# A change to a kernel

A Trainium2 kernel in raw Bass. Each change is traced through the code before it is run; then its result is given, and at the end why.

## The inputs

From the reference program:

~~~python
kernel_name = 'mk_flamingo_gated_d1_seqx_r4_4faa87'
~~~

The reference program's inputs, by name, type and shape:

~~~text
x: float32 [8, 512, 256]
ctx_1024: float32 [8, 512, 256]
g_xattn: float32 [1]
g_ffn: float32 [1]
L0_xattn_wq: float32 [256, 256]
L0_xattn_bq: float32 [256]
L0_xattn_wk: float32 [256, 256]
L0_xattn_bk: float32 [256]
L0_xattn_wv: float32 [256, 256]
L0_xattn_bv: float32 [256]
L0_xattn_wo: float32 [256, 256]
L0_xattn_bo: float32 [256]
L0_xattn_pos_bias: float32 [512, 512]
L0_xattn_gamma: float32 [256]
L0_xattn_beta: float32 [256]
L0_xattn_w1: float32 [256, 1024]
L0_xattn_b1: float32 [1024]
L0_xattn_w2: float32 [1024, 256]
L0_xattn_b2: float32 [256]
L0_ffn_W_r: float32 [256, 256]
L0_ffn_W_k: float32 [256, 256]
L0_ffn_W_v: float32 [256, 256]
L0_ffn_mu_r: float32 [256]
L0_ffn_mu_k: float32 [256]
~~~

## The kernel

This version passes the check below. Parts that the changes do not touch are left out, as marked.

~~~python
from contextlib import ExitStack
import concourse.bass as bass
from concourse import mybir
F32 = mybir.dt.float32
F32R = mybir.dt.float32r
ALU = mybir.AluOpType
ACT = mybir.ActivationFunctionType
AX_X = mybir.AxisListType.X
P = 128
BATCH = 8
T = 512
D = 256
# ... lines 13 to 15 left out
TT = T // P
DC = D // P
HC = H // P
NQ = HC // 2
PAIR = 1024
HD = 6
WIN = 2 * P
# ... lines 23 to 34 left out
def flamingo_gated_block(nc, A_x, A_ctx, A_vec, A_rows, A_far, A_pos, A_wk, A_wq, A_wv, A_wo,
                         A_w1, A_w2, A_fk, A_fr, A_fv, out):
    ctx = ExitStack()
    with ctx:
        def sb(name, cols, dt=F32):
            return ctx.enter_context(nc.sbuf_tensor(name, [P, cols], dt))[:, :]
        def sem(name):
            return ctx.enter_context(nc.semaphore(name))
# ... lines 43 to 58 left out
        ew_hi = sb("ew_hi", TT * WIN, F32R)
        ew_lo = sb("ew_lo", TT * WIN, F32R)
# ... lines 61 to 87 left out
        x_in = sb("x_in", TT * D)
# ... lines 89 to 92 left out
        xr_hi, xr_lo = hid_hi[0], hid_lo[0]
# ... lines 94 to 96 left out
        KINDS = ("head", "mid", "ff", "fin")
# ... lines 98 to 105 left out
        ps = ctx.enter_context(nc.psum_tensor("ps", [P, 4 * PAIR], F32))
        def bank(pair, b=0, n=512):
            o = pair * PAIR + 512 * b
            return ps[:, o:o + n]
# ... lines 110 to 132 left out
        norm_done = {k: sem(f"norm_{k}_done") for k in ("head", "mid", "fin")}
        emb_bo_done, ff_sum_done = sem("emb_bo_done"), sem("ff_sum_done")
        a_scaled_done, a_rows_done = sem("a_scaled_done"), sem("a_rows_done")
        emb_done, emb_turned, emb_hi_done, emb_lo_done = (sem("emb_done"), sem("emb_turned"), sem("emb_hi_done"),
                                                          sem("emb_lo_done"))
# ... lines 138 to 142 left out
        den_done, num_done, den_read, recip_done = sem("den_done"), sem("num_done"), sem("den_read"), sem("recip_done")
# ... lines 144 to 148 left out
        beta_w1_done, b1_done = sem("beta_w1_done"), sem("b1_done")
        w1_done, hid_shifted, neg_b1_done = sem("w1_done"), sem("hid_shifted"), sem("neg_b1_done")
        hid_hi_done, hid_lo_done, w2_done, ff_half_done = (sem("hid_hi_done"), sem("hid_lo_done"), sem("w2_done"),
                                                           sem("ff_half_done"))
        x_beta_done, scaled_done, x1_done = sem("x_beta_done"), sem("scaled_done"), sem("x1_done")
        fin_turned, xn_t_done, delta_done = sem("fin_turned"), sem("xn_t_done"), sem("delta_done")
        xk_done, xr_done = sem("xk_done"), sem("xr_done")
        xk_hi_done, xk_lo_done, xr_hi_done, xr_lo_done = (sem("xk_hi_done"), sem("xk_lo_done"), sem("xr_hi_done"),
                                                              sem("xr_lo_done"))
        fk_done, fr_done, fv_done = sem("fk_done"), sem("fr_done"), sem("fv_done")
# ... lines 159 to 165 stand in the diff
        def most(count, top):
            return min(count, top) if isinstance(count, int) else count
        def has(n):
            return not isinstance(n, int) or 0 <= n < BATCH
        def f32(ap):
            return ap.bitcast(F32)
        def tile(ap, a, n=D):
            return ap[:, a * n:(a + 1) * n]
        def low(eng, dst, src, hi, ready, count, done):
            eng.wait_ge(ready, count)
            eng.tensor_tensor(dst, src, f32(hi), ALU.subtract).then_inc(done, 1)
# ... lines 177 to 183 stand in the diff
        def y_low(eng, n):
            low(eng, y_lo, y, y_hi, y_hi_done, n + 1, y_lo_done)
        def sq_low(eng, n):
            low(eng, sq_lo, xk, sq_hi, sq_hi_done, n + 1, sq_lo_done)
        def make_emb(eng, n, p):
            eng.wait_ge(ctx_landed, 16 * (n + 1))
            eng.wait_ge(norm_done["head"], TT * (n + 1))
            eng.tensor_tensor(emb[p], x_in, emb[p], ALU.add).then_inc(emb_done, 1)
        def is_last(n):
            return isinstance(n, int) and n == BATCH - 1
        def delta_of(eng, n):
            after(eng, out_stored, 16 * n)
            for c in range(DC):
                o = c * (T + 1)
                eng.wait_ge(xn_t_done, DC * n + c + 1)
                eng.tensor_tensor(tile(out_sb, c, T), xn_t[:, o + 1:o + 1 + T], xn_t[:, o:o + T],
                                  ALU.subtract).then_inc(delta_done, 1)
        def hid_of(n, q):
            if is_last(n) and q >= 2:
                return (hid[q % 2],) + ((emb_hi, emb_lo) if q == 2 else (ek_hi, ek_lo))
            return hid[q % 2], hid_hi[q % 2], hid_lo[q % 2]
        def hid_free(eng, n, q):
            if is_last(n) and q >= 2:
                eng.wait_ge(*((v_done, BATCH) if q == 2 else (wo_done, BATCH)))
# ... lines 208 to 214 stand in the diff
            return half(ap, h)[:, D * c:D * (c + 1)]
        def xn_half(h, shift):
            return xn_t.rearrange("p (c t) -> p c t", c=DC)[:, :, 2 * P * h + shift:2 * P * (h + 1) + shift]
        last_delta_t, last_xk_t, last_xr_t, last_y = hid[0], hid[1], gate_q, y
        def x1_of(n):
            return emb[BATCH % 2] if is_last(n) else x1
        def run_steps(eng, step):
            for n in range(1, BATCH):
                step(n, n % 2)
        def ew_window(j):
# ... lines 225 to 247 left out
        def _(sp):
            def batch_dma(sb_tile, dram, n):
                return sb_tile.rearrange("p (b a d) -> p b a d", b=1, a=TT), rows_of(dram, n)
            def load_x(n):
                after(sp, emb_done, n)
                sp.dma_start(*batch_dma(x_in, A_x, n)).then_inc(x_landed, 16)
# ... lines 254 to 257 left out
            def load_again(n):
                after(sp, x1_done, TT * n)
# ... lines 260 to 283 left out
            def step(i, p):
                if has(i - 1):
                    load_again(i - 1)
                if has(i + 2):
                    load_x(i + 2)
                    load_ctx(i + 2, p)
                if has(i - 2):
# ... lines 291 to 294 left out
            for h in range(2):
                sp.wait_ge(out_done, BATCH + h)
                sp.dma_start(rows_of(out, BATCH - 1)[:, :, 2 * h:2 * h + 2],
                             half(last_y, h).rearrange("p (b a d) -> p b a d", b=1, a=2)).then_inc(out_stored, 16)
            sp.wait_ge(out_stored, 16 * (BATCH + 1))
        @block.gpsimd
        def _(pool):
            def stats(kind, n):
# ... lines 303 to 306 left out
                pool.tensor_tensor(nm[kind], mvs[:, 0], minus_one, ALU.mult).then_inc(ve_done[kind], 1)
                pool.wait_ge(ve_done[kind], 2 * (n + 1))
                if kind == "ff":
                    after(pool, x1_done, TT * n)
# ... lines 311 to 314 left out
                pool.tensor_tensor(nmr[kind], nm[kind], rs[kind], ALU.mult).then_inc(nmr_done[kind], 1)
# ... lines 316 to 321 left out
            def scale_a(n, p):
# ... lines 323 to 325 left out
                with_row(a_rows[p], norm, gamma_rows, ALU.mult, a_scaled_done)
# ... lines 327 to 329 left out
            def unit_low(u):
                pool.wait_ge(w_hi_done, u + 1)
                pool.tensor_tensor(w_lo[u], stage[UNIT_STAGE[u]], f32(w_hi[u]), ALU.subtract).then_inc(w_lo_done[u], 1)
# ... lines 333 to 350 left out
            stats("head", 0)
# ... lines 352 to 362 left out
            for a in range(TT):
                v = tile(far_in, TT + a, FAR)
                pool.tensor_scalar(v, v, c_col[:, a:a + 1], None, ALU.mult).then_inc(far_masked, 1)
            stats("head", 1)
# ... lines 367 to 369 left out
            low(pool, emb_lo, xk, emb_hi, emb_raw_done, 1, emb_lo_done)
# ... lines 371 to 375 left out
            stats("head", 2)
            make_emb(pool, 2, 0)
            pool.wait_ge(dve_const, 4)
            def step(i, p):
                a, b, d, e = i - 2, i - 1, i + 1, i + 2
                ev_low(i)
                if has(a):
# ... lines 383 to 385 left out
                if has(d):
                    emb_plus_bo(d, 1 - p)
                y_low(pool, i)
                if has(e):
                    stats("head", e)
                if has(a):
                    sq_low(pool, a)
# ... lines 393 to 396 left out
                if is_last(i):
                    finish_a(i, p)
                if has(e):
# ... lines 400 to 403 left out
            def last_stats(kind, h):
# ... lines 405 to 408 left out
                pool.tensor_tensor(ve[kind][:, cols], mvs[:, 1][:, cols], eps_col[:, cols], ALU.add).then_inc(ve_done[kind], 1)
                if kind == "fin":
                    pool.tensor_tensor(nm[kind][:, cols], mvs[:, 0][:, cols], minus_one[:, cols], ALU.mult
                                       ).then_inc(ve_done[kind], 1)
                pool.wait_ge(ve_done[kind], 2 * (BATCH - 1) + (h + 1) * (2 if kind == "fin" else 1))
                pool.wait_ge(*((norm_done["fin"], TT * (BATCH - 1)) if kind == "fin" else (x1_done, TT * (BATCH - 1))))
                pool.tensor_tensor(rs[kind][:, cols], ve[kind][:, cols], minus_half[:, cols], ALU.pow
                                   ).then_inc(rs_done[kind], 1)
                if kind == "fin":
# ... lines 418 to 440 stand in the diff
        def _(dve):
            def row_stats(kind, n, src, between=None):
                after(dve, mv_done[kind], TT * n)
                for a in range(TT):
                    dve.bn_stats(tile(st[kind], a, HD), tile(src, a)).then_inc(st_done[kind], 1)
                if between is not None:
                    between()
                dve.wait_ge(st_done[kind], TT * (n + 1))
                after(dve, ve_done[kind], 2 * n)
# ... lines 450 to 454 left out
            def head_stats(n):
                dve.wait_ge(x_landed, 16 * (n + 1))
                row_stats("head", n, x_in)
            def emb_low(n):
                dve.wait_ge(emb_hi_done, n + 1)
                dve.tensor_tensor(emb_lo, pair(0), f32(emb_hi), ALU.subtract).then_inc(emb_lo_done, 1)
            def key_max(n, src=1):
# ... lines 462 to 467 left out
                for c in range(DC):
                    bk = vec[:, C_BK + c:C_BK + c + 1]
                    dve.tensor_scalar(kbias[:, c:c + 1], neg_kmax[:, c:c + 1], bk, bk, ALU.subtract, ALU.add
# ... lines 471 to 495 left out
            def keys_low(n):
                dve.wait_ge(ek_hi_done, n + 1)
                dve.tensor_tensor(ek_lo, pair(0), f32(ek_hi), ALU.subtract).then_inc(ek_lo_done, 1)
            def weigh_values(n):
                dve.wait_ge(val_done, n + 1)
                dve.tensor_tensor(val, pair(0), val, ALU.mult).then_inc(ev_done, 1)
            def unit_low(u):
# ... lines 503 to 505 left out
                if u in W1_UNITS:
                    k = u - W1_UNITS[0]
                    dve.scalar_tensor_tensor(out=lo, in0=raw, scalar=vec[:, C_GAMMA + k:C_GAMMA + k + 1], in1=hi,
                                             op0=ALU.mult, op1=ALU.subtract).then_inc(w_lo_done[u], 1)
                else:
                    dve.tensor_tensor(lo, raw, hi, ALU.subtract).then_inc(w_lo_done[u], 1)
            def sums_low(n, part):
                dve.wait_ge(sums_hi_done, 2 * n + part + 1)
                r = sums_r[part]
                dve.tensor_tensor(r[64:FAR], bank(2, part, D)[64:FAR], f32(r)[64:FAR], ALU.subtract).then_inc(sums_lo_done, 1)
            def recip(n, c):
# ... lines 517 to 520 left out
                dve.scalar_tensor_tensor(out=tile(y, c, T), in0=tile(gate_q, c, T), scalar=1.0, in1=bank(1, c),
                                         op0=ALU.add, op1=ALU.mult).then_inc(den_read, 1)
                dve.wait_ge(den_read, DC * n + c + 1)
                dve.reciprocal(tile(y, c, T), tile(y, c, T)).then_inc(recip_done, 1)
            def make_y(n):
                for c in range(DC):
                    dve.wait_ge(num_done, DC * n + c + 1)
                    dve.wait_ge(recip_done, DC * n + c + 1)
                    dve.tensor_tensor(tile(y, c, T), bank(2, c), tile(y, c, T), ALU.mult).then_inc(y_done, 1)
            def scale_ff(n):
# ... lines 531 to 535 left out
                for a in range(TT):
                    dve.scalar_tensor_tensor(out=tile(x1_of(n), a), in0=tile(res, a), scalar=mv["ff"][:, 2 * a:2 * a + 1],
                                             in1=gamma_t, op0=ALU.subtract, op1=ALU.mult).then_inc(scaled_done, 1)
            def finish_x1(n):
                dve.wait_ge(rs_done["ff"], n + 1)
                dve.wait_ge(x_beta_done, n + 1)
                for a in range(TT):
                    dve.wait_ge(scaled_done, TT * n + a + 1)
                    dve.scalar_tensor_tensor(out=tile(x1_of(n), a), in0=tile(x1_of(n), a), scalar=rs["ff"][:, a:a + 1],
                                             in1=tile(x_beta, a), op0=ALU.mult, op1=ALU.add).then_inc(x1_done, 1)
            def ff_sum(n, p):
                after(dve, norm_done["mid"], most(TT * (n + 2), TT * BATCH))
                dve.wait_ge(a_rows_done, n + 1)
                for h in range(2):
                    dve.wait_ge(*((ff_half_done, n + 1) if h == 0 else (w2_done, NQ * (n + 1))))
# ... lines 551 to 555 left out
            def fin_stats(n):
                dve.wait_ge(x1_done, TT * (n + 1))
                row_stats("fin", n, x1_of(n))
            def normalise_tiles(kind, src, tiles):
                dst = x_in if kind == "head" else norm
                for a in tiles:
                    dve.tensor_scalar(tile(dst, a), tile(src, a), rs[kind][:, a:a + 1], nmr[kind][:, a:a + 1],
                                      ALU.mult, ALU.add).then_inc(norm_done[kind], 1)
# ... lines 564 to 567 left out
            def normalise_fin(n):
                dve.wait_ge(mid_turned, most(n + 2, BATCH))
                dve.wait_ge(a_scaled_done, most(n + 2, BATCH))
                dve.wait_ge(nmr_done["fin"], n + 1)
                normalise_tiles("fin", x1_of(n), range(FIN_DVE))
            def mixed(n, dst, mu, done, chunks):
                for c in chunks:
                    dve.wait_ge(delta_done, DC * n + c + 1)
                    dve.scalar_tensor_tensor(out=tile(dst, c, T), in0=tile(out_sb, c, T), scalar=vec[:, mu + c:mu + c + 1],
                                             in1=xn_t[:, c * (T + 1):c * (T + 1) + T], op0=ALU.mult, op1=ALU.add
# ... lines 578 to 580 left out
            def mix_r(n, chunks=range(DC)):
                mixed(n, xr, C_MUR, xr_done, chunks)
            def square(n):
                dve.wait_ge(relu_k_done, n + 1)
                dve.tensor_tensor(xk, xk, pair(0), ALU.mult).then_inc(sq_done, 1)
            def gate_ffn(n):
                dve.wait_ge(fv_done, n + 1)
                dve.wait_ge(tanh_r_done, n + 1)
                dve.scalar_tensor_tensor(out=out_sb, in0=xr, scalar=1.0, in1=pair(0), op0=ALU.add, op1=ALU.mult
                                         ).then_inc(gated_done, 1)
            def make_out(n):
                dve.wait_ge(gated_done, n + 1)
                dve.scalar_tensor_tensor(out=out_sb, in0=out_sb, scalar=gates[:, 1:2], in1=x1, op0=ALU.mult, op1=ALU.add
# ... lines 594 to 616 left out
            def a_low(n):
                dve.wait_ge(a_hi_done, DC * (n + 1))
                dve.tensor_tensor(a_lo, pair(2), f32(a_hi), ALU.subtract).then_inc(a_lo_done, 1)
            def make_b1():
# ... lines 621 to 623 left out
                dve.tensor_scalar(neg_b1, b1, -1.0, None, ALU.mult).then_inc(neg_b1_done, 1)
            def hidden_low(n, q):
                j = NQ * n + q
                shifted, _, lo = hid_of(n, q)
                hid_free(dve, n, q)
                for b in range(2):
                    m = 2 * q + b
                    dve.wait_ge(hid_shifted, 2 * j + b + 1)
                    dve.scalar_tensor_tensor(out=tile(lo, b, T), in0=bank(relu_pair(n, q), b), scalar=neg_b1[:, m:m + 1],
                                             in1=tile(shifted, b, T), op0=ALU.max, op1=ALU.subtract
                                             ).then_inc(hid_lo_done, 1)
# ... lines 635 to 638 left out
            dve.wait_ge(nmr_done["head"], 1)
            normalise_tiles("head", x_in, range(TT - FIRST_DVE, TT))
            dve.wait_ge(ctx_landed, 16)
            dve.wait_ge(norm_done["head"], TT)
            for h in range(2):
                v = tile(emb[0], h, 2 * D)
                dve.tensor_tensor(v, tile(x_in, h, 2 * D), v, ALU.add
# ... lines 646 to 657 left out
            for j in range(TT):
                dve.wait_ge(ew_hi_done, j // 2 * 2 + 2)
                dve.tensor_tensor(band(ew_lo, j), ew_window(j), f32(band(ew_hi, j)), ALU.subtract
# ... lines 661 to 663 left out
            dve.tensor_tensor(far_c[32:64], bank(1, 1)[32:64], f32(far_c)[32:64], ALU.subtract).then_inc(far_lo_done, 1)
# ... lines 665 to 667 left out
            unit_low(2)
            sums_low(0, 1)
            recip(0, 1)
            make_y(0)
            y_low(dve, 0)
            first_attention_sum()
            key_max(1)
            normalise_mid(0)
            make_b1()
            unit_low(3)
# ... lines 678 to 685 stand in the diff
            dve.wait_ge(dve_const, 2)
            dve.tensor_scalar(beta_t, beta_t, gates[:, 0:1], None, ALU.mult).then_inc(dve_const, 1)
            dve.tensor_scalar(gates[:, 1:2], gates[:, 2:3], 0.5, None, ALU.mult).then_inc(dve_const, 1)
            keys_low(1)
            weigh_values(1)
            hidden_low(0, 1)
            dve.wait_ge(dve_const, 4)
            def step(i, p):
                a, b, d, e = i - 2, i - 1, i + 1, i + 2
                sums_low(i, 0)
                recip(i, 0)
                sums_low(i, 1)
                if has(a):
                    mix_k(a)
                if has(d):
                    emb_low(d)
                recip(i, 1)
                if has(a):
                    mix_r(a)
                make_y(i)
                if has(a):
                    square(a)
                if has(d):
# ... lines 709 to 712 left out
                if has(e):
                    head_stats(e)
                hidden_low(b, 2)
                if has(d):
                    sum_keys(d)
                attention_sum(i, p)
                hidden_low(b, 3)
                if has(a):
                    gate_ffn(a)
                normalise_mid(i)
                if has(a):
# ... lines 724 to 729 left out
                hidden_low(i, 0)
                hidden_low(i, 1)
                normalise_fin(b)
                if has(d):
# ... lines 734 to 738 left out
            def last_sum(h):
# ... lines 740 to 742 left out
                dve.tensor_tensor(half(res, h), bank(3, h), half(a_rows[b % 2], h), ALU.add).then_inc(ff_sum_done, 1)
# ... lines 744 to 756 left out
            def last_fin_stats(h):
                dve.wait_ge(x1_done, TT * b + 2 * h + 2)
                last_row_stats("fin", h, x1_of(b))
            def last_scale(h):
                dve.wait_ge(mv_done["ff"], TT * (BATCH - 1) + 2 * h + 2)
                dve.wait_ge(res_done, b)
                for t in (2 * h, 2 * h + 1):
                    dve.scalar_tensor_tensor(out=tile(x1_of(b), t), in0=tile(res, t), scalar=mv["ff"][:, 2 * t:2 * t + 1],
                                             in1=gamma_t, op0=ALU.subtract, op1=ALU.mult).then_inc(scaled_done, 1)
            def last_finish(h):
                dve.wait_ge(rs_done["ff"], BATCH + h)
                dve.wait_ge(x_beta_done, BATCH)
                for t in (2 * h, 2 * h + 1):
                    dve.wait_ge(scaled_done, TT * b + t + 1)
                    dve.scalar_tensor_tensor(out=tile(x1_of(b), t), in0=tile(x1_of(b), t), scalar=rs["ff"][:, t:t + 1],
                                             in1=tile(x_beta, t), op0=ALU.mult, op1=ALU.add).then_inc(x1_done, 1)
            def last_normalise(h):
                dve.wait_ge(mid_turned, BATCH)
                dve.wait_ge(a_scaled_done, BATCH)
                dve.wait_ge(fin_turned, DC * b)
                dve.wait_ge(nmr_done["fin"], BATCH + h)
                t = 2 * h + 1
                dve.tensor_scalar(tile(norm, t), tile(x1_of(b), t), rs["fin"][:, t:t + 1], nmr["fin"][:, t:t + 1],
                                  ALU.mult, ALU.add).then_inc(last_norm_dve, 1)
            def last_difference(h):
                dve.wait_ge(xn_t_done, DC * (BATCH - 1) + h + 1)
                dve.wait_ge(hid_lo_done, 2 * NQ * BATCH)
                dve.tensor_tensor(half(last_delta_t, h).rearrange("p (c t) -> p c t", c=DC), xn_half(h, 1), xn_half(h, 0),
                                  ALU.subtract).then_inc(delta_done, 1)
            def last_mix(dst, mu, h, done):
                dve.wait_ge(delta_done, DC * (BATCH - 1) + h + 1)
                for c in range(DC):
                    dve.scalar_tensor_tensor(out=chunk(dst, h, c), in0=chunk(last_delta_t, h, c),
                                             scalar=vec[:, mu + c:mu + c + 1], in1=xn_half(h, 0)[:, c], op0=ALU.mult, op1=ALU.add
                                             ).then_inc(done, 1)
            def last_mix_k(h):
                last_mix(last_xk_t, C_MUK, h, xk_done)
            def last_mix_r(h):
                dve.wait_ge(den_read, DC * BATCH)
                last_mix(last_xr_t, C_MUR, h, xr_done)
            def last_xk_low(h):
# ... lines 798 to 803 stand in the diff
                dve.scalar_tensor_tensor(out=half(last_y, h), in0=half(last_y, h), scalar=1.0, in1=bank(3, h),
                                         op0=ALU.add, op1=ALU.mult).then_inc(gated_done, 1)
            def last_out(h):
                dve.wait_ge(gated_done, BATCH + h)
                dve.scalar_tensor_tensor(out=half(last_y, h), in0=half(last_y, h), scalar=gates[:, 1:2],
                                         in1=half(x1_of(b), h), op0=ALU.mult, op1=ALU.add).then_inc(out_done, 1)
            hidden_low(b, 2)
# ... lines 811 to 841 stand in the diff
            for h in range(2):
                last_gate(h)
                last_out(h)
        @block.scalar
        def _(act):
            def normalise_tile(kind, src, a):
                act.activation(tile(x_in if kind == "head" else norm, a), tile(src, a), ACT.Identity, bias=nmr[kind][:, a:a + 1],
                               scale=rs[kind][:, a:a + 1]).then_inc(norm_done[kind], 1)
            def normalise(kind, n, src):
                if kind == "head":
                    after(act, emb_done, n)
                elif kind == "mid":
                    after(act, fin_turned, DC * (n - 1))
                else:
                    act.wait_ge(mid_turned, most(n + 2, BATCH))
                    act.wait_ge(a_scaled_done, most(n + 2, BATCH))
                act.wait_ge(nmr_done[kind], n + 1)
                for a in range(FIN_DVE if kind == "fin" else 0, TT - FIRST_DVE if kind == "mid" else TT):
                    normalise_tile(kind, src, a)
# ... lines 861 to 877 left out
            def exp_q(n, src=1):
                act.wait_ge(q_done, n + 1)
                after(act, den_read, DC * n)
# ... lines 881 to 896 left out
            def turned_copy(n):
                after(act, xr_done, DC * n)
                for c in range(DC):
                    o = c * (T + 1) + 1
                    act.wait_ge(fin_turned, DC * n + c + 1)
                    act.activation(xn_t[:, o:o + T], bank(2, c), ACT.Copy).then_inc(xn_t_done, 1)
            def mixed_high(n):
                for c in range(DC):
                    act.wait_ge(xk_done, DC * n + c + 1)
# ... lines 906 to 913 stand in the diff
                act.wait_ge(xk_lo_done, n + 1)
                act.activation(xk, pair(0), ACT.Relu).then_inc(relu_k_done, 1)
            def tanh_r(n):
                act.wait_ge(fr_done, n + 1)
                act.activation(xr, pair(2), ACT.Tanh, scale=0.5).then_inc(tanh_r_done, 1)
            def square_high(n):
                act.wait_ge(sq_done, n + 1)
                act.wait_ge(num_done, most(DC * (n + 3), DC * BATCH))
                act.activation(sq_hi, xk, ACT.Copy).then_inc(sq_hi_done, 1)
# ... lines 923 to 925 left out
            def a_high(n):
                after(act, w1_done, NQ * n)
# ... lines 928 to 930 left out
            def hidden_high(n, q):
                j = NQ * n + q
# ... lines 933 to 954 left out
            act.wait_ge(nmr_done["head"], 1)
            for a in range(TT - FIRST_DVE):
                normalise_tile("head", x_in, a)
# ... lines 958 to 975 left out
            for j in range(TT):
                act.wait_ge(pos_turned, j // 2 + 1)
                act.activation(band(ew_hi, j), ew_window(j), ACT.Copy).then_inc(ew_hi_done, 1)
# ... lines 979 to 982 left out
            normalise("head", 1, x_in)
# ... lines 984 to 993 left out
            normalise("mid", 0, res)
# ... lines 995 to 998 left out
            normalise("head", 2, x_in)
# ... lines 1000 to 1003 left out
            def step(i, p):
                a, b, d, e = i - 2, i - 1, i + 1, i + 2
                if has(d):
# ... lines 1007 to 1011 left out
                    unit_high(7)
                if has(a):
                    mixed_high(a)
                    mixed_r_high(a)
                    relu_k(a)
                y_high(i)
                if has(a):
                    square_high(a)
                    tanh_r(a)
# ... lines 1021 to 1029 stand in the diff
                    exp_q(d)
                hidden_high(i, 0)
                hidden_high(i, 1)
                normalise("fin", b, x1)
                if has(d):
                    ek_high(d)
                if not is_last(i):
                    turned_copy(b)
                if has(d):
                    sums_high(d, 0)
# ... lines 1040 to 1042 left out
            def last_normalise(h):
                act.wait_ge(mid_turned, BATCH)
                act.wait_ge(a_scaled_done, BATCH)
                act.wait_ge(fin_turned, DC * b)
                act.wait_ge(nmr_done["fin"], BATCH + h)
                t = 2 * h
                act.activation(tile(norm, t), tile(x1_of(b), t), ACT.Identity, bias=nmr["fin"][:, t:t + 1],
                               scale=rs["fin"][:, t:t + 1]).then_inc(norm_done["fin"], 1)
# ... lines 1051 to 1054 left out
            def last_xk_high(h):
                act.wait_ge(fk_done, b)
                act.wait_ge(xk_done, DC * (b + h + 1))
                act.activation(half(xk_hi, h), half(last_xk_t, h), ACT.Copy).then_inc(xk_hi_done, 1)
            def last_xr_high(h):
                act.wait_ge(ff_half_done, BATCH + 1)
                act.wait_ge(xr_done, DC * (b + h + 1))
                act.activation(half(xr_hi, h), half(last_xr_t, h), ACT.Copy).then_inc(xr_hi_done, 1)
            def last_relu_k(h):
                act.wait_ge(fk_done, BATCH + h)
                act.wait_ge(xk_lo_done, BATCH + h)
# ... lines 1066 to 1072 stand in the diff
                act.wait_ge(fr_done, BATCH + h)
                act.activation(half(last_y, h), bank(2, h), ACT.Tanh, scale=0.5).then_inc(tanh_r_done, 1)
            hidden_high(b, 2)
            hidden_high(b, 3)
# ... lines 1077 to 1099 stand in the diff
                return pe.matmul(o, s, m, start=start, stop=stop, skip_group_check=True)
            def turn(dst, src, done, by_chunk=False):
                for c in range(DC):
                    for a in range(TT):
                        last = pe.transpose(bank(dst, c)[:, a * P:(a + 1) * P],
                                            src[:, D * a + c * P:D * a + (c + 1) * P], ident)
                    if by_chunk or c == DC - 1:
                        last.then_inc(done, 1)
            def turn_back(dst, src, done):
                for a in range(TT):
# ... lines 1110 to 1163 left out
            def relus_read(count):
                after(pe, hid_lo_done, 2 * count)
# ... lines 1166 to 1169 left out
            def keys(n, dst=1):
                pe.wait_ge(emb_hi_done, n + 1)
                if dst == 1:
                    after(pe, den_read, DC * n)
                channels_out(dst, unit(0, 0), emb_hi, emb_lo, emb_lo_done, n + 1, k_done)
            def queries(n, dst=1, keys_in=1):
                if keys_in != 1:
                    pe.wait_ge(den_read, DC * n)
                elif dst == 1:
                    pe.wait_ge(ek_done, DC * (n + 1))
                    relus_read(NQ * (n - 1))
                channels_out(dst, unit(0, 1), emb_hi, emb_lo, emb_lo_done, n + 1, q_done)
            def values(n, dst=1, between=None):
                if dst == 1:
                    pe.wait_ge(exp_q_done, DC * (n + 1))
                rows_out(dst, unit(1, 0), emb_hi, emb_lo, emb_lo_done, n + 1, v_done, None, between, between is not None)
            def turn_keys(n):
                pe.wait_ge(emb_lo_done, n + 1)
                relus_read(NQ * (n - 1) + 1)
# ... lines 1189 to 1195 left out
            def weigh(n, part, dst, hi, lo, lo_ready, done, between=None, ahead=None):
                near(dst, 0, hi, (ew_hi, ew_lo), True)
                if part == 0:
                    pe.wait_ge(lo_ready, n + 1)
                    near(dst, 0, lo, (ew_hi,))
                    after(pe, xn_t_done, DC * (n - 1))
                    relus_read(NQ * (n - 1) + 2)
# ... lines 1203 to 1215 left out
                if part == 1:
                    near(dst, 0, lo, (ew_hi,))
# ... lines 1218 to 1220 left out
                near(dst, 1, hi, (ew_hi, ew_lo), True)
                near(dst, 1, lo, (ew_hi,))
# ... lines 1223 to 1226 left out
            def weigh_first():
# ... lines 1228 to 1233 left out
                for c in range(DC):
                    near(1, c, ek_hi, (ew_hi, ew_lo), True)
# ... lines 1236 to 1238 left out
                    near(1, c, ek_lo, (ew_hi,))
# ... lines 1240 to 1246 left out
            def channels_and_beta(dst, w, m, done):
# ... lines 1248 to 1256 left out
                pe.wait_ge(emb_lo_done, 2)
# ... lines 1258 to 1262 left out
            def hidden(n, q, hi_count=None):
                for k in range(DC):
                    if hi_count is not None:
                        pe.wait_ge(a_hi_done, hi_count + k + 1)
                    for b in range(2):
                        m = 2 * q + b
                        for w in (w_hi, w_lo):
                            mm(bank(relu_pair(n, q), b), w[2 + k][:, m * P:(m + 1) * P], tile(a_hi, k, T), k == 0 and w is w_hi, False)
                pe.wait_ge(a_lo_done, n + 1)
                for b in range(2):
                    m = 2 * q + b
                    for k in range(DC):
                        last = mm(bank(relu_pair(n, q), b), w_hi[2 + k][:, m * P:(m + 1) * P], tile(a_lo, k, T), False, k == DC - 1)
                last.then_inc(w1_done, 1)
            def add_hidden(n, q):
                _, hi, lo = hid_of(n, q)
                def add(part, act_part, a, last_part):
                    for b in range(2):
                        m = 2 * q + b
                        s = act_part[:, T * b + a * P:T * b + (a + 1) * P]
                        for w in part:
                            o = mm(tile(pair(3), a), s, tile(w[4 + m // 4], m % 4),
                                   q == 0 and a % 2 == 0 and b == 0 and part is hi_lo and w is w_hi,
                                   last_part and q == NQ - 1 and a % 2 == 1 and b == 1)
                    return o
                hi_lo, hi_only = (w_hi, w_lo), (w_hi,)
                if q == 0:
                    after(pe, ff_sum_done, DC * n)
                pe.wait_ge(hid_hi_done, 2 * (NQ * n + q + 1))
                for a in range(TT):
                    add(hi_lo, hi, a, False)
                pe.wait_ge(hid_lo_done, 2 * (NQ * n + q + 1))
                for a in range(TT):
                    last = add(hi_only, lo, a, True)
                    if q == NQ - 1 and a == TT // 2 - 1:
                        last.then_inc(ff_half_done, 1)
                last.then_inc(w2_done, 1)
            def turn_fin(n):
                pe.wait_ge(norm_done["fin"], TT * (n + 1))
                relus_read(most(NQ * (n + 1) + 2, NQ * BATCH))
                turn(2, norm, fin_turned, by_chunk=True)
            def ffn_k(n):
                pe.wait_ge(emb_lo_done, most(n + 4, BATCH))
                channels_out(0, unit(6, 0), xk_hi, xk_lo, xk_lo_done, n + 1, fk_done, xk_hi_done, DC * n)
            def ffn_r(n):
                pe.wait_ge(y_done, most(DC * (n + 3), DC * BATCH))
                pe.wait_ge(xn_t_done, DC * (n + 1))
                pe.wait_ge(xr_hi_done, n + 1)
                hi, lo = xr_split(n)
# ... lines 1312 to 1318 stand in the diff
                    mm(bank(3, 1)[:, 0:P], ident, ident, True, True)
            pe.wait_ge(ident_set, 2)
            identity_products(25)
            for h in range(2):
                pe.wait_ge(*((emb_half_done, 1) if h == 0 else (emb_done, 1)))
                for c in range(DC):
                    for a in range(2 * h, 2 * h + 2):
                        last = pe.transpose(bank(0, c)[:, a * P:(a + 1) * P],
                                            emb[0][:, D * a + c * P:D * a + (c + 1) * P], ident)
            last.then_inc(emb_turned, 1)
# ... lines 1329 to 1363 left out
            pe.wait_ge(den_read, DC)
            for k in range(DC):
                pe.wait_ge(unit_landed[W1_UNITS[k]], unit_count(W1_UNITS[k]))
            channels_and_beta(1, unit(0, 0), 0, k_done)
            pe.wait_ge(y_hi_done, 1)
            rows_out(2, unit(1, 1), y_hi, y_lo, y_lo_done, 1, wo_done, wo_half_done)
            channels_and_beta(0, unit(0, 1), DC * DC, q_done)
            pe.wait_ge(norm_done["mid"], TT)
            turn(2, norm, mid_turned)
            pe.wait_ge(b1_done, 1)
            for u in W1_UNITS:
                pe.wait_ge(w_lo_done[u], 1)
# ... lines 1376 to 1383 stand in the diff
            pe.wait_ge(val_done, 2)
            add_hidden(0, 0)
            pe.wait_ge(w_lo_done[5], 1)
            def step(i, p):
                a, b, d = i - 2, i - 1, i + 1
                pe.wait_ge(ek_hi_done, i + 1)
                pe.wait_ge(val_done, i + 1)
                weigh(i, 0, 1, ek_hi, ek_lo, ek_lo_done, den_done)
                if has(d):
                    turn_emb(d, 1 - p)
                pe.wait_ge(ev_hi_done, i + 1)
                pe.wait_ge(sums_lo_done, 2 * i + 1)
                weigh(i, 1, 2, ev_hi, ev_lo, ev_lo_done, num_done, lambda: add_hidden(b, 1))
                if has(a):
                    if a == 0:
                        for u in (6, 7):
                            pe.wait_ge(w_lo_done[u], 1)
# ... lines 1401 to 1411 stand in the diff
                rows_out(2, unit(1, 1), y_hi, y_lo, y_lo_done, i + 1, wo_done)
                pe.wait_ge(ek_done, most(DC * (b + 3), DC * BATCH))
                pe.wait_ge(den_read, most(DC * (b + 2), DC * BATCH))
                hidden(b, 3)
# ... lines 1416 to 1424 stand in the diff
                    pe.wait_ge(gated_done, a + 1)
                relus_read(NQ * i - 1)
                hidden(i, 0, DC * i)
                hidden(i, 1)
                if has(d):
                    values(d)
                    turn_keys(d)
                if not is_last(i):
                    add_hidden(i, 0)
                    turn_fin(b)
            run_steps(pe, step)
            a, b = BATCH - 2, BATCH - 1
            def add_last(q, h):
                _, hi, lo = hid_of(b, q)
                tiles = (2 * h, 2 * h + 1)
                pe.wait_ge(hid_hi_done, 2 * (NQ * b + q + 1))
# ... lines 1441 to 1446 left out
                pe.wait_ge(hid_lo_done, 2 * (NQ * b + q + 1))
                for t in tiles:
                    for c in range(2):
                        m = 2 * q + c
                        last = mm(tile(pair(3), t), lo[:, T * c + t * P:T * c + (t + 1) * P], tile(w_hi[4 + m // 4], m % 4),
                                  False, q == NQ - 1 and t % 2 == 1 and c == 1)
                if q == NQ - 1:
                    last.then_inc(ff_half_done, 1)
            def last_turn(h):
                pe.wait_ge(norm_done["fin"], TT * b + h + 1)
                pe.wait_ge(last_norm_dve, h + 1)
# ... lines 1458 to 1490 left out
            def last_gates(h):
                pe.wait_ge(tanh_r_done, a + 1)
                pe.wait_ge(xr_hi_done, BATCH + h)
                last_rows(bank(2, h), unit(6, 1), xr_hi, xr_lo, h, xr_lo_done, BATCH + h, fr_done)
            def last_values(h):
                pe.wait_ge(sq_hi_done, BATCH + h)
                last_rows(bank(3, h), unit(7, 0), sq_hi, sq_lo, h, *((sq_lo_done, BATCH) if h == 0 else (last_sq_lo, 1)), fv_done)
            def turn_and_first_keys():
                last_turn(1)
                last_keys(0)
            pe.wait_ge(den_read, DC * BATCH)
            relus_read(NQ * b)
# ... lines 1503 to 1513 stand in the diff
            pe.wait_ge(sq_done, a + 1)
            ffn_v(a, turn_and_first_keys)
            last_gates(0)
            last_keys(1)
            last_gates(1)
            last_values(0)
            last_values(1)
_SHAPE = (BATCH, T, D)
def kernel(x, ctx_1024, g_xattn, g_ffn, L0_xattn_wq, L0_xattn_bq, L0_xattn_wk, L0_xattn_bk, L0_xattn_wv, L0_xattn_bv,
# ... lines 1523 to 1555 left out
~~~

## The check

Each version is built for the chip and then run in the instruction-level simulator with its race detector on. The run must end, and the outputs must be finite and agree with the reference within bounds. A version can fail by a data race, a semaphore race, a deadlock, NaN or inf, wrong values, a read of memory that it has not written, or a refusal by the build. The simulator fills memory that was never written with NaN and refuses most reads of bytes that still belong to an earlier tile.

## Change 1, to the kernel above

~~~diff
--- before.py
+++ after.py
@@ -159,7 +159,7 @@
         relu_k_done, sq_done, sq_hi_done, sq_lo_done, tanh_r_done = (sem("relu_k_done"), sem("sq_done"), sem("sq_hi_done"),
                                                                    sem("sq_lo_done"), sem("tanh_r_done"))
         gated_done, out_done = sem("gated_done"), sem("out_done")
-        last_norm_dve, last_sq, last_sq_lo = sem("last_norm_dve"), sem("last_sq"), sem("last_sq_lo")
+        last_norm_dve, last_sq_lo = sem("last_norm_dve"), sem("last_sq_lo")
         def after(eng, s, count):
             if not isinstance(count, int) or count > 0:
                 eng.wait_ge(s, count)
@@ -177,7 +177,7 @@
         def xk_low(eng, n):
             low(eng, xk_lo, xk, xk_hi, xk_hi_done, DC * (n + 1), xk_lo_done)
         def xr_split(n):
-            return (ew_hi, ew_lo) if isinstance(n, int) and n == BATCH - 2 else (xr_hi, xr_lo)
+            return (ew_hi, ew_lo) if isinstance(n, int) and n in (BATCH - 3, BATCH - 2) else (xr_hi, xr_lo)
         def xr_low(eng, n):
             hi, lo = xr_split(n)
             low(eng, lo, xr, hi, xr_hi_done, n + 1, xr_lo_done)
@@ -208,7 +208,9 @@
             else:
                 after(eng, w2_done, NQ * n + q - 1)
         def relu_pair(n, q):
-            return (0, 2, 1, 0)[q] if is_last(n) else (0, 2, 0, 1)[q]
+            if is_last(n):
+                return (0, 2, 1, 0)[q]
+            return (0, 2, 1, 0)[q] if isinstance(n, int) and n == BATCH - 2 else (0, 2, 0, 1)[q]
         def half(ap, h):
             return ap[:, PAIR // 2 * h:PAIR // 2 * (h + 1)]
         def chunk(ap, h, c):
@@ -418,23 +420,15 @@
                     pool.wait_ge(rs_done[kind], BATCH + h)
                     pool.tensor_tensor(nmr[kind][:, cols], nm[kind][:, cols], rs[kind][:, cols], ALU.mult
                                        ).then_inc(nmr_done["fin"], 1)
-            def last_xr_low(h):
-                pool.wait_ge(xr_hi_done, BATCH + h)
-                pool.tensor_tensor(half(xr_lo, h), half(last_xr_t, h), f32(half(xr_hi, h)), ALU.subtract
-                                   ).then_inc(xr_lo_done, 1)
             a, b = BATCH - 2, BATCH - 1
             x_plus_beta(b)
             xk_low(pool, a)
             last_stats("ff", 0)
+            pool.wait_ge(x1_done, TT * b + 2)
             xr_low(pool, a)
             last_stats("fin", 0)
             last_stats("ff", 1)
             last_stats("fin", 1)
-            sq_low(pool, a)
-            last_xr_low(0)
-            pool.wait_ge(relu_k_done, BATCH)
-            pool.tensor_tensor(half(last_xk_t, 0), half(last_xk_t, 0), half(last_xk_t, 0), ALU.mult).then_inc(sq_done, 1)
-            last_xr_low(1)
             pool.wait_ge(sq_hi_done, BATCH)
             pool.tensor_tensor(half(sq_lo, 0), half(last_xk_t, 0), f32(half(sq_hi, 0)), ALU.subtract).then_inc(sq_lo_done, 1)
         @block.vector
@@ -678,8 +672,8 @@
             a_low(0)
             sum_keys(1)
             head_stats(2)
+            hidden_low(0, 0)
             keep_values(1, 3)
-            hidden_low(0, 0)
             dve.wait_ge(act_const, 3)
             dve.tensor_tensor(bias_rows, bias_rows, beta_t, ALU.add).then_inc(dve_const, 1)
             dve.tensor_scalar(gamma_t, gamma_t, gates[:, 0:1], None, ALU.mult).then_inc(dve_const, 1)
@@ -798,6 +792,13 @@
                 dve.wait_ge(xk_hi_done, DC * (BATCH - 1) + h + 1)
                 dve.tensor_tensor(half(xk_lo, h), half(last_xk_t, h), f32(half(xk_hi, h)), ALU.subtract
                                   ).then_inc(xk_lo_done, 1)
+            def last_xr_low(h):
+                dve.wait_ge(xr_hi_done, BATCH + h)
+                dve.tensor_tensor(half(xr_lo, h), half(last_xr_t, h), f32(half(xr_hi, h)), ALU.subtract
+                                  ).then_inc(xr_lo_done, 1)
+            def last_square(h):
+                dve.wait_ge(relu_k_done, BATCH + h)
+                dve.tensor_tensor(half(last_xk_t, h), half(last_xk_t, h), bank(1, h), ALU.mult).then_inc(sq_done, 1)
             def last_gate(h):
                 dve.wait_ge(fv_done, BATCH + h)
                 dve.wait_ge(tanh_r_done, BATCH + h)
@@ -811,31 +812,34 @@
             hidden_low(b, 3)
             delta_of(dve, a)
             mix_k(a)
+            mix_r(a)
             last_sum(0)
             last_ff_stats(0)
             last_scale(0)
-            mix_r(a)
             last_finish(0)
             last_fin_stats(0)
             last_sum(1)
             last_ff_stats(1)
             last_scale(1)
             last_normalise(0)
+            last_finish(1)
             square(a)
-            last_finish(1)
             last_fin_stats(1)
             last_difference(0)
+            last_normalise(1)
             last_mix_k(0)
-            last_normalise(1)
+            sq_low(dve, a)
             last_xk_low(0)
             last_mix_r(0)
             last_difference(1)
             last_mix_k(1)
+            last_xr_low(0)
+            last_xk_low(1)
             last_mix_r(1)
-            last_xk_low(1)
+            last_square(0)
+            last_xr_low(1)
             gate_ffn(a)
-            dve.wait_ge(relu_k_done, BATCH + 1)
-            dve.tensor_tensor(half(last_xk_t, 1), half(last_xk_t, 1), bank(1, 1), ALU.mult).then_inc(last_sq, 1)
+            last_square(1)
             make_out(a)
             dve.wait_ge(sq_hi_done, BATCH + 1)
             dve.tensor_tensor(half(sq_lo, 1), half(last_xk_t, 1), f32(half(sq_hi, 1)), ALU.subtract).then_inc(last_sq_lo, 1)
@@ -906,8 +910,9 @@
                     act.activation(tile(xk_hi, c, T), tile(xk, c, T), ACT.Copy).then_inc(xk_hi_done, 1)
             def mixed_r_high(n):
                 act.wait_ge(xr_done, DC * (n + 1))
-                if isinstance(n, int) and n == BATCH - 2:
+                if isinstance(n, int) and n in (BATCH - 3, BATCH - 2):
                     act.wait_ge(num_done, DC * BATCH)
+                    act.wait_ge(fr_done, BATCH - 3 if n == BATCH - 3 else BATCH - 2)
                 act.activation(xr_split(n)[0], xr, ACT.Copy).then_inc(xr_hi_done, 1)
             def relu_k(n):
                 act.wait_ge(fk_done, n + 1)
@@ -1021,9 +1026,11 @@
                 if has(d):
                     exp_keys(d)
                 hidden_high(b, 2)
-                if has(e):
+                if has(e) and i > 1:
                     normalise("head", e, x_in)
                 hidden_high(b, 3)
+                if i == 1:
+                    normalise("head", e, x_in)
                 normalise("mid", i, res)
                 a_high(i)
                 if has(d):
@@ -1066,7 +1073,7 @@
                 act.activation(half(last_xk_t, h), bank(1, h), ACT.Relu).then_inc(relu_k_done, 1)
             def last_square_high(h):
                 act.wait_ge(fv_done, b)
-                act.wait_ge(*((sq_done, BATCH) if h == 0 else (last_sq, 1)))
+                act.wait_ge(sq_done, BATCH + h)
                 act.activation(half(sq_hi, h), half(last_xk_t, h), ACT.Copy).then_inc(sq_hi_done, 1)
             def last_tanh_r(h):
                 act.wait_ge(y_lo_done, BATCH)
@@ -1077,23 +1084,23 @@
             turned_copy(a)
             mixed_high(a)
             mixed_r_high(a)
+            relu_k(a)
             last_normalise(0)
-            relu_k(a)
             square_high(a)
             last_turned_copy(0)
             tanh_r(a)
+            last_normalise(1)
             last_xk_high(0)
-            last_normalise(1)
             last_turned_copy(1)
             last_xr_high(0)
             last_relu_k(0)
             last_xk_high(1)
-            last_square_high(0)
             last_tanh_r(0)
             last_xr_high(1)
+            last_square_high(0)
             last_relu_k(1)
+            last_tanh_r(1)
             last_square_high(1)
-            last_tanh_r(1)
         @block.tensor
         def _(pe):
             def mm(o, s, m, start, stop):
@@ -1312,7 +1319,7 @@
                 rows_out(2, unit(6, 1), hi, lo, xr_lo_done, n + 1, fr_done)
             def ffn_v(n, before_low=None):
                 pe.wait_ge(sq_hi_done, n + 1)
-                relus_read(most(NQ * (n + 1) + 3, NQ * BATCH))
+                relus_read(NQ * (n + 2) if n >= BATCH - 3 else NQ * (n + 1) + 3)
                 rows_out(0, unit(7, 0), sq_hi, sq_lo, sq_lo_done, n + 1, fv_done, before_low=before_low)
             def identity_products(count):
                 for _ in range(count):
@@ -1376,8 +1383,8 @@
             def first_hidden():
                 pe.wait_ge(exp_q_done, DC * 2)
                 hidden(0, 0, 0)
+                hidden(0, 1)
             values(1, 3, first_hidden)
-            hidden(0, 1)
             pe.wait_ge(ek_done, DC * 2)
             turn_keys(1)
             pe.wait_ge(w_lo_done[4], 1)
@@ -1401,11 +1408,15 @@
                     ffn_k(a)
                 if has(d):
                     keys(d)
+                if is_last(i):
+                    pe.wait_ge(den_read, DC * BATCH)
+                    hidden(b, 2)
                 if has(a):
                     ffn_r(a)
                     pe.wait_ge(sq_done, a + 1)
-                pe.wait_ge(emb_lo_done, most(b + 3, BATCH))
-                hidden(b, 2)
+                if not is_last(i):
+                    pe.wait_ge(emb_lo_done, b + 3)
+                    hidden(b, 2)
                 if has(a):
                     pe.wait_ge(tanh_r_done, a + 1)
                 pe.wait_ge(y_hi_done, i + 1)
@@ -1416,9 +1427,12 @@
                 if has(a):
                     ffn_v(a)
                 add_hidden(b, 2)
-                add_hidden(b, 3)
+                if not is_last(i):
+                    add_hidden(b, 3)
                 pe.wait_ge(norm_done["mid"], TT * (i + 1))
                 turn(2, norm, mid_turned)
+                if is_last(i):
+                    add_hidden(b, 3)
                 if has(d):
                     queries(d)
                 if has(a):
@@ -1503,11 +1517,12 @@
             hidden(b, 2)
             relus_read(NQ * b + 1)
             hidden(b, 3)
-            turn_fin(a)
             pe.wait_ge(ff_sum_done, DC * b)
             for h in range(2):
                 for q in range(NQ):
                     add_last(q, h)
+                    if h == 0 and q == 0:
+                        turn_fin(a)
             ffn_k(a)
             ffn_r(a)
             last_turn(0)
~~~

### Trace

1. Hunks in order.
- `last_sq` goes.
- `xr_split` sends n=5 as well as n=6 to `ew_hi`/`ew_lo`.
- `relu_pair` for n=6 becomes (0,2,1,0).
- Pool tail: loses `last_xr_low`, `sq_low(a)` and the square of half 0; gains a wait on `x1_done`.
- DVE prologue: `hidden_low(0, 0)` goes ahead of `keep_values(1, 3)`.
- DVE gains `last_xr_low` and `last_square`; its tail is reordered.
- `mixed_r_high` gains a wait on `fr_done`.
- ACT: the i=1 head normalise moves; `last_square_high` waits on `sq_done`; the tail is reordered.
- PE: `ffn_v` count, `hidden(0,1)` inside `values`, last-step order of `hidden(b,2)` and `add_hidden(b,3)`, and `turn_fin(a)` after `add_last(0,0)`.

2. Is `ew_hi` free when n=5 is split into it? That happens in step 7. `act.wait_ge(num_done, DC * BATCH)` waits for 16, the end of `weigh(7,1)`. TensorE matmuls complete in order, so every earlier `near` read is over. Size: TT*WIN = 4*256 = 1024 columns, and `xr` is 2*512 = 1024. For n=6 the same buffer is rewritten after `fr_done` 6, which is `ffn_r(5)`. Pool writes `ew_lo` only after `xr_hi_done` 6 or 7, so it inherits both guards.

3. Can the num_done wait hold ACT in a cycle? `weigh(7,1)` needs `ev_hi`, `sums_lo` and `add_hidden(6,1)`. The visible `sums_high(d,0)` runs in the step before; the rest of those ACT lines is left out. `mixed_r_high(6)` already waited on the same 16. `fr_done` 5 and 6 come from `ffn_r(4)` and `ffn_r(5)` in steps 6 and 7, before the reader asks. No cycle is seen.

4. What does the split do for n=5? `xr_hi, xr_lo = hid_hi[0], hid_lo[0]`. In step 7 `hidden(6,2)` now precedes `ffn_r(5)`, whose operand was in `hid_hi[0]`, the buffer that `hidden_high(6,2)` writes. That operand is now `ew_hi`, so they are disjoint. The older tenant, hidden (6,0), is guarded by `w2_done` >= 4*6+2-1 = 25 in the `hid_free` rule.

5. PSUM pairs in step 7.
- `hidden(6,2)` goes to pair 1. Its tenant is the denominator of `weigh(7,0)`, read by `recip` with `den_read`; 16 is waited for. `keys(d)` does not run at i=7.
- `hidden(6,3)` goes to pair 0. Its tenant is `ffn_k(5)`, read by `relu_k` and then `square`; `sq_done` 6 is waited for before it.
- `ffn_v(5)` overwrites pair 0. `relus_read(NQ * (n + 2))` gives 28, hence `hid_lo_done` 56, which includes (6,3). ACT's own read precedes `hid_shifted`.
- `hidden(7,0)` to pair 0 waits for `gated_done` 6.
- `hidden(7,2)` to pair 1 waits for `relus_read` 28.
- `hidden(7,3)` to pair 0 waits for 29, that is (7,0).

6. Does the 28 count deadlock? `hidden_low(6,3)` follows `attention_sum(7)` on DVE, whose `wo_done` 8 PE issues before `ffn_v(5)`. It precedes `gate_ffn(5)`, which is what needs `ffn_v(5)`. `hidden_high(6,3)` needs `w2_done` 26 from `add_hidden(6,1)`, inside `weigh`. For n=6 the count is 32, and `add_last` has already waited for all of hidden 7.

7. `add_hidden(6,3)` after the mid turn: the turn waits for `norm_done["mid"]` 32. That needs `res` from `attention_sum(7)`, not `w2_done` 28. `ff_sum(6)` itself waits for mid 32, so it was always later. `hidden_high(7,1)` needs `w2_done` 28, which PE reaches before `hidden(7,1)`. `a_high(7)` needs `w1_done` 28, already issued.

8. `turn_fin(6)` after `add_last(0,0)`: `add_last` needs hidden (7,0) only, and `ff_sum_done` 14 from step 7. The turn writes pair 2, with `relus_read` 30 freeing (7,1); the open group is in pair 3, another bank, so no `has_written` bit is cleared. `delta_of(6)` and `turned_copy(6)` then follow hidden (7,3) on their engines, which the turn does not wait behind.

9. Prologue. `hidden(0,1)` writes pair 2, from which `a_low(0)` reads. `hidden(0,0)` ahead of it already waits for `a_lo_done` 1, so the read is over. `values` is in pair 3. On DVE, `hidden_low(0,0)` waits for ACT, which waits for `hidden(0,0)`; `turn_keys(1)` already required this read before reusing pair 0. ACT lines 995 to 998 and 1000 to 1003 are left out. At i=1 the later head normalise feeds only batch 3's embedding, needed in step 2; `hidden(0,3)` asks for nothing of batch 3.

10. Pool tail: `x1_done` 30 is `last_finish(0)`, which needs `rs_done["ff"]` 8 from the preceding `last_stats("ff", 0)` and `ff_half_done` from `add_last(3,0)`. Neither needs `xr_low(6)`. `nmr_done["fin"]` 8 follows `xr_low(6)`, and DVE asks for it only in `last_normalise(0)`. This closes.

11. Tail as a chain:
- `ffn_k(6)`, `relu_k(6)`, `square(6)`, `square_high(6)`, then `last_turned_copy(0)`.
- DVE `last_difference(0)`, `last_normalise(1)`, `last_mix_k(0)`, `sq_low(6)` (after `sq_hi_done` 7), `last_xk_low(0)`.
- PE's `last_turn(1)` and `last_keys(0)` sit before the low half of `ffn_v(6)` and find all of these.
- `last_difference(1)` needs `last_turned_copy(1)`, after `last_turn(1)`.
- `last_xr_low(0)` reaches `last_gates(0)`; `last_xk_high(1)` needs `last_mix_k(1)`; `last_tanh_r(0)` needs `fr_done` 8; `last_xr_high(1)` needs `last_mix_r(1)`; `last_square_high(0)` needs `last_square(0)`; then `last_relu_k(1)`.
No member waits for a later one on its own queue.

12. Semaphores now raised by two engines. `xr_lo_done`: Pool gives 7, DVE 8 and 9. Can DVE's meet the wait for 7? DVE is behind `last_difference(0)`, hence `last_turn(0)`, which PE issues after `ffn_r(6)` waited for 7. `sq_lo_done`: Pool 6, DVE 7, Pool 8. DVE passed `gate_ffn(5)` (`fv_done` 6, after 6 was waited for); Pool's last follows `sq_hi_done` 8, behind `fv_done` 7. `sq_done` is now all DVE: 7, 8, 9. Ordered.

13. `last_square` reads `bank(1,h)`: one PSUM input and one SBUF input, legal for VectorE. It runs after `relu_k_done`, so the ACT read is finished; PE at `last_keys(1)` writes the other bank. relu(k)*k equals relu(k) squared. Later `last_gates` and `last_values` use pairs 2 and 3. The target of `last_turn` is left out, but both turns precede `last_keys(0)`.

14. `mix_r(6)` earlier: it overwrites `xr` after `gate_ffn(5)`, whose `gated_done` the output step waited for. `sq_low` on DVE reads `xk`, which nothing rewrites. The `sq_lo` and `xk_lo` declarations are left out.

15. Forecast: no fault is found in the printed lines. The riskiest new access is `ffn_v(5)` over `hidden(6,3)` in pair 0, closed by `relus_read(NQ * (n + 2) if n >= BATCH - 3 ...)`; next comes `ew_hi` reuse, closed by the `num_done` and `fr_done` waits. The remaining risk lies in aliases and ACT lines not printed. A pass is expected.

Verdict before the run: it passes the check (chance of passing: 85 in 100).

### Result

The version passed the check. It also gave the right result on a Trainium2 chip.

## Why change 1 passed

A near version failed with a data race:

~~~text
PsumBankConflict: PSUM bank conflict (core 0): Activation READ(ps) and the earlier PE WRITE(ps) both use PSUM bank 0, partitions 0-31, and nothing orders them: the earlier instruction is PE instruction #2678 and engine Activation is only synchronized with PE instructions through #2658.
Prior Instruction I-6137 :  PE Matmult out=[dt.float32@ps_set+256:[[4096, 128], [1, 256]]] in=[dt.float32r@w_hi7_set+256:[[512, 128], [1, 256]], dt.float32r@ev_lo_set+640:[[1024, 128], [1, 128]]] start_tensor_calc=False stop_tensor_calc=True tile_size=(128, 128) tile_position=(0, 0) 
[cut]
~~~

From that version to this one:

~~~diff
--- before.py
+++ after.py
@@ -1320,5 +1320,5 @@
             def ffn_v(n, before_low=None):
                 pe.wait_ge(sq_hi_done, n + 1)
-                relus_read(most(NQ * (n + 1) + 3, NQ * BATCH))
+                relus_read(NQ * (n + 2) if n >= BATCH - 3 else NQ * (n + 1) + 3)
                 rows_out(0, unit(7, 0), sq_hi, sq_lo, sq_lo_done, n + 1, fv_done, before_low=before_low)
             def identity_products(count):
~~~

The easiest place to break is PSUM pair 0 in the last loop step. `relu_pair` now gives batch 6 the pairs `(0, 2, 1, 0)`, so `hidden(6, 3)` fills pair 0 and `ffn_v(5)` overwrites it next. The old count, 4·6+3 = 27, covered `hidden(6, 2)`, which the old map put in pair 0. `hidden(6, 3)` is the 28th block. The line `relus_read(NQ * (n + 2) if n >= BATCH - 3 else NQ * (n + 1) + 3)` asks for 28, so `hid_lo_done` must reach 56, which needs both halves of `hidden_low(6, 3)` and the `hid_shifted` increments before them.

The near version has the new map and the old 27. Its message names bank 0, a PE write with `w_hi7` (unit 7, which `ffn_v` uses), and an Activation read ordered only through PE #2658, while the write is #2678. The reader is likely `hidden_high(6, 3)`; the message does not name it.

The rule comes from the PSUM page and the message: two engines touching one bank and quadrant need an order between them. For batch 6's `ffn_v`, the old 31 would have been enough, since every `hid_lo_done` of batch 7 was already waited for in `add_last`.

The trace in hindsight. The forecast was right. Steps 5 and 6 decided it: 28 blocks, `hid_lo_done` 56, and no cycle, because `wo_done` 8 is issued before `ffn_v(5)`. The last step named this same access as the riskiest, and the near version's message supports it. Step 5's "ACT's own read precedes `hid_shifted`" rests on the left-out body of `hidden_high`; steps 9, 13 and 14 also lean on left-out lines. The pass settles, for the simulated run, the doubts on `ew_hi` reuse, on `xr_lo_done` and `sq_lo_done` raised by two engines, and on the reordered tail. The separate chip run gave the right result.

To carry over. When a change moves a block to another PSUM pair, recount each wait that guards the next overwrite of that pair: it must cover the block now living there, and its readers must not queue behind the overwriting matmuls.
